# A change to a kernel

A Trainium2 kernel in Tile for eight cores. Each change is traced through the code before it is run; then its result is given, and at the end why.

## The inputs

From the reference program:

~~~python
kernel_name = 'mk_xattn_ffn_d2_seqx_r8_6b52ad'
~~~

The reference program's inputs, by name, type and shape, before any split over the cores:

~~~text
x: bfloat16 [8, 128, 512]
ctx_4096: bfloat16 [8, 128, 512]
L0_xattn_Wt: bfloat16 [128, 128]
L0_xattn_Wp: bfloat16 [128, 128]
L0_xattn_Wg: bfloat16 [128, 128]
L0_xattn_Wz: bfloat16 [128, 16]
L0_xattn_gn_w: bfloat16 [128]
L0_xattn_gn_b: bfloat16 [128]
L0_ffn_weight_q: bfloat16 [512, 512]
L0_ffn_fp8_scales: bfloat16 [2048]
L0_ffn_bias: bfloat16 [512]
L1_xattn_Wq: bfloat16 [1536, 512]
L1_xattn_Wk: bfloat16 [384, 512]
L1_xattn_Wv: bfloat16 [384, 512]
L1_xattn_Wo: bfloat16 [512, 1536]
L1_ffn_kernel: bfloat16 [512, 512]
L1_ffn_bias: bfloat16 [512]
~~~

## The kernel

This version passes the check below.

~~~python
import math
from contextlib import ExitStack
import concourse.bass as bass
import concourse.tile as tile
from concourse import mybir
BF = mybir.dt.bfloat16
F16 = mybir.dt.float16
F32 = mybir.dt.float32
ALU = mybir.AluOpType
ACT = mybir.ActivationFunctionType
AX = mybir.AxisListType
ET = mybir.EngineType
MAGIC = 12582912.0
HB = 1536.0
def input_shard_spec():
    m = ("core_a", "core_b", "hbm")
    return {
        "x": (m, None, None),
        "ctx_4096": (m, None, None),
        "L1_xattn_Wq": (m, None),
        "L1_xattn_Wo": (m, None),
        "L1_ffn_kernel": (None, m),
    }
def kernel(tc, ins, outs):
    nc = tc.nc
    V, A, G, T, S = nc.vector, nc.scalar, nc.gpsimd, nc.tensor, nc.sync
    out = outs[0]
    es = ExitStack()
    with (
        tc.sbuf_pool(name="w", bufs=1) as wp,
        tc.sbuf_pool(name="wk", bufs=4) as sp,
        tc.psum_pool(name="pt", bufs=3) as ptp,
        tc.psum_pool(name="pm", bufs=2) as pmp,
        tc.psum_pool(name="pw", bufs=1) as pwp,
        tc.psum_pool(name="ps", bufs=2) as psp,
        tc.manual_schedule(engines={ET.PE, ET.DVE, ET.Activation, ET.Pool, ET.SP}),
    ):
        def sb(shape, dt, name):
            return wp.tile(shape, dt, name=name)
        def col(name, n=1):
            return wp.tile([128, n], F32, name=name)
        cs = sb([128, 512], BF, "cs")
        xs = sb([128, 512], BF, "xs")
        w0 = {n: sb([128, 128], BF, "n" + n) for n in ("Wp", "Wg", "Wt")}
        wz = sb([128, 16], BF, "wz")
        gnw = sb([128, 1], BF, "gnw")
        gnb = sb([128, 1], BF, "gnb")
        wqn = sb([128, 4, 512], BF, "wqn")
        fsc = sb([128, 4, 4], BF, "fsc")
        b0 = sb([128, 512], BF, "b0")
        b1 = sb([4, 512], BF, "b1")
        wkn = sb([128, 3, 512], BF, "wkn")
        wvn = sb([128, 3, 512], BF, "wvn")
        wqs = sb([96, 2, 512], BF, "wqs")
        wos = sb([128, 768], BF, "wos")
        kns = sb([128, 4, 64], BF, "kns")
        wqt = sb([128, 4, 2, 96], BF, "wqt")
        wot = sb([128, 12, 64], BF, "wot")
        wom = sb([128, 12], F32, "wom")
        womT = sb([128, 8, 12], F32, "womT")
        kdt = sb([128, 4, 64], BF, "kdt")
        wqT = sb([128, 8, 4 * 2 * 96], BF, "wqT")
        woT = sb([128, 8, 12 * 64], BF, "woT")
        kd = sb([128, 8, 4 * 64], BF, "kd")
        evs = [sb([128, 8, 256], BF, f"every{i}") for i in range(2)]
        cc = es.enter_context(tc.collective(replica_groups=[list(range(8))],
                                            shared_outs=[wqT[:], womT[:], woT[:], kd[:], evs[0][:], evs[1][:]], sems=6))
        S.dma_start(out=cs[:], in_=ins["ctx_4096"][0])
        A.dma_start(out=wz[:], in_=ins["L0_xattn_Wz"][:, :])
        A.dma_start(out=w0["Wg"][:], in_=ins["L0_xattn_Wg"][:, :])
        S.dma_start(out=xs[:], in_=ins["x"][0])
        S.dma_start(out=w0["Wp"][:], in_=ins["L0_xattn_Wp"][:, :])
        A.dma_start(out=w0["Wt"][:], in_=ins["L0_xattn_Wt"][:, :])
        nc.scalar.preload_act_table_set("natural_log_exp_and_others")
        S.dma_start(out=fsc[:], in_=ins["L0_ffn_fp8_scales"][:].rearrange("(b p k) -> p b k", p=128, k=4))
        S.dma_start(out=wqn[:], in_=ins["L0_ffn_weight_q"][:, :].rearrange("(b p) k -> p b k", p=128))
        S.dma_start(out=gnw[:], in_=ins["L0_xattn_gn_w"][:].rearrange("(p o) -> p o", o=1))
        S.dma_start(out=wqs[:], in_=ins["L1_xattn_Wq"][:, :].rearrange("(b p) k -> p b k", p=96))
        for h in range(2):
            S.dma_start(out=wos[64 * h:64 * h + 64, :], in_=ins["L1_xattn_Wo"][:, 768 * h:768 * h + 768])
        S.dma_start(out=b0[:], in_=ins["L0_ffn_bias"][:].rearrange("(o n) -> o n", o=1).to_broadcast([128, 512]))
        S.dma_start(out=wkn[:], in_=ins["L1_xattn_Wk"][:, :].rearrange("(b p) k -> p b k", p=128))
        S.dma_start(out=wvn[:], in_=ins["L1_xattn_Wv"][:, :].rearrange("(b p) k -> p b k", p=128))
        wzb = sb([128, 8, 16], BF, "wzb")
        idf = sb([128, 128], F32, "idf")
        gm = sb([128, 8, 16], F32, "gm")
        idb = sb([128, 128], BF, "idb")
        idh = sb([128, 128], F16, "idh")
        wrm = sb([128, 512], BF, "wrm")
        o512 = sb([128, 2], BF, "o512")
        eps = col("eps")
        hb16 = col("hb16")
        vv = sb([128, 2, 4, 97], BF, "vv")
        b4 = sb([128, 512], BF, "b4")
        q4 = sb([128, 128], BF, "q4")
        V.memset(wrm[:], 1.0)
        V.memset(eps[:], 1e-5)
        V.memset(o512[:], 0.0)
        V.memset(o512[0:64, 0:1], 1.0 / 512.0)
        V.memset(o512[64:128, 1:2], 1.0 / 512.0)
        V.memset(hb16[:], HB)
        V.memset(vv[:, :, :, 96:97], 1.0)
        V.memset(b4[:], 0.0)
        V.memset(q4[:], 0.0)
        G.memset(idf[:], 0.0)
        G.affine_select(out=idf[:], in_=idf[:], compare_op=ALU.not_equal, fill=1.0, base=0,
                        pattern=[[-1, 128]], channel_multiplier=1)
        G.memset(gm[:], 1.0 / 16.0)
        G.affine_select(out=gm[:], in_=gm[:], compare_op=ALU.is_ge, fill=0.0, base=0,
                        pattern=[[-16, 8], [0, 16]], channel_multiplier=1)
        G.affine_select(out=gm[:], in_=gm[:], compare_op=ALU.is_ge, fill=0.0, base=15,
                        pattern=[[16, 8], [0, 16]], channel_multiplier=-1)
        G.tensor_tensor(wzb[:], gm[:], wz[:].unsqueeze(1).to_broadcast([128, 8, 16]), ALU.mult)
        G.dma_start(out=gnb[:], in_=ins["L0_xattn_gn_b"][:].rearrange("(p o) -> p o", o=1))
        G.dma_start(out=kns[:], in_=ins["L1_ffn_kernel"][:, :].rearrange("(b p) f -> p b f", p=128))
        G.dma_start(out=b1[:], in_=ins["L1_ffn_bias"][:].rearrange("(o n) -> o n", o=1).to_broadcast([4, 512]))
        V.tensor_copy(idb[:], idf[:])
        V.tensor_copy(idh[:], idf[:])
        gmf = gm[:].rearrange("p a b -> p (a b)")
        def flat(t):
            return t[:].rearrange("p a b -> p (a b)")
        dm = pwp.tile([128, 512], F32, name="pw")
        def warm(n, t=None):
            for _ in range(n):
                T.matmul((t or dm)[:], lhsT=wrm[:, :128], rhs=wrm[:], start=True, stop=True)
        def warm_s(n):
            for _ in range(n):
                T.matmul(dm[:, :128], lhsT=wrm[:, :128], rhs=wrm[:, :128], start=True, stop=True)
        def tr(srcs, dt=BF):
            p = ptp.tile([128, 1024], dt, name="ptp")
            for i, s in enumerate(srcs):
                T.transpose(p[:, i * 128:(i + 1) * 128], s, (idb if dt is BF else idh)[:])
            return p
        nsc = -1.0 / math.sqrt(96.0)
        def bcast(dst, src, j):
            return cc.remote_dma_broadcast_einops(dst[:], src, remote_sem=cc.sems[j], repeat="R p f -> S p R f")
        junk = sb([128, 512], BF, "junk")
        sc_j = sb([128, 512], BF, "scj")
        warm(4)
        cst = col("cst", 6)
        cmv = col("cmv", 2)
        st = col("xst", 6)
        mv = col("xmv", 2)
        csc = sb([128, 512], BF, "csc")
        cmb = sb([128, 1], BF, "cmb")
        wgT = sb([128, 128], BF, "wgT")
        wzT = sb([128, 128], BF, "wzT")
        uT = sb([128, 128], BF, "uT")
        wpT = sb([128, 128], BF, "wpT")
        gsb = sb([128, 512], F32, "gsb")
        xh = sb([128, 512], BF, "xh")
        lx = col("lx")
        rx = col("rx")
        warm_s(5)
        V.bn_stats(cst[:], cs[:])
        V.bn_aggr(cmv[:], cst[:])
        V.bn_stats(st[:], xs[:])
        pz_ = tr([flat(wzb)])
        V.tensor_copy(wzT[:], pz_[:, :128])
        V.tensor_scalar(csc[:], cs[:], cmv[:, 0:1], None, ALU.subtract)
        V.bn_aggr(mv[:], st[:])
        p = tr([w0["Wg"][:]])
        A.copy(wgT[:], p[:, :128])
        V.tensor_copy(cmb[:], cmv[:, 0:1])
        A.activation(lx[:], mv[:, 1:2], ACT.Ln, bias=eps[:])
        p = tr([w0["Wp"][:]])
        warm_s(2)
        pz = psp.tile([128, 128], F32, name="ps")
        T.matmul(pz[:], lhsT=w0["Wt"][:], rhs=wzT[:], start=True, stop=True)
        V.tensor_copy(wpT[:], p[:, :128])
        A.copy(uT[:], pz[:])
        A.activation(rx[:], lx[:], ACT.Exp, scale=-0.5)
        pgg = pmp.tile([128, 512], F32, name="pm")
        T.matmul(pgg[:], lhsT=wgT[:], rhs=cs[:], start=True, stop=True)
        warm_s(1)
        fs32 = col("fs32", 4)
        V.tensor_copy(fs32[:], fsc[:, 2, :])
        V.tensor_scalar(xh[:], xs[:], mv[:, 0:1], rx[:], ALU.subtract, ALU.mult)
        A.copy(gsb[:], pgg[:])
        pwq = ptp.tile([128, 4, 2, 96], BF, name="ptp")
        def q_tr(d):
            for b in range(2):
                T.transpose(pwq[:, d, b, :], wqs[:, b, d * 128:(d + 1) * 128], idb[:96, :96])
        pu = psp.tile([128, 512], F32, name="ps")
        T.matmul(pu[:], lhsT=uT[:], rhs=csc[:], start=True, stop=True)
        pp = pmp.tile([128, 512], F32, name="pm")
        pub = pmp.tile([128, 1], F32, name="pm")
        T.matmul(pub[:], lhsT=uT[:], rhs=cmb[:], start=True, stop=True)
        T.matmul(pp[:], lhsT=wpT[:], rhs=xh[:], start=True, stop=True)
        wd = sb([128, 4, 4, 128], BF, "wd")
        def wd_block(b, eng, k0=0, k1=4):
            eng.tensor_tensor(wd[:, b, k0:k1], wqn[:, b, k0 * 128:k1 * 128].rearrange("p (k c) -> p k c", k=k1 - k0),
                              fsc[:, b, k0:k1].unsqueeze(2).to_broadcast([128, k1 - k0, 128]), ALU.mult)
        umv = col("umv", 4)
        V.memset(umv[:, 1:2], 0.0)
        xsc = sb([128, 512], F32, "xsc")
        G.tensor_tensor(xsc[:], xs[:], csc[:], ALU.add)
        A.activation(sc_j[:], pu[:], ACT.Square, scale=1.0 / math.sqrt(512.0), accum_out=umv[:, 2:3])
        arow = col("arow")
        V.tensor_copy(umv[:, 0:1], pub[:])
        V.tensor_scalar(umv[:, 3:4], umv[:, 0:1], umv[:, 0:1], None, ALU.mult)
        gnw32 = col("gnw32")
        V.scalar_tensor_tensor(junk[:], pp[:], 1.0, gsb[:], ALU.mult, ALU.mult, accum_out=arow[:])
        wd_block(0, G)
        wd_block(1, G)
        def wd2(k):
            A.activation(wd[:, 2, k, :], wqn[:, 2, k * 128:(k + 1) * 128], ACT.Copy, scale=fs32[:, k:k + 1])
        wd2(0)
        warm(2)
        cT = sb([128, 4, 128], BF, "cT")
        pa_ = pmp.tile([128, 1], F32, name="pm")
        pg = psp.tile([128, 2], F32, name="ps")
        T.matmul(pg[:], lhsT=gmf, rhs=umv[:, 0:4:3], start=True, stop=False)
        T.matmul(pg[:], lhsT=gmf, rhs=umv[:, 1:3], start=False, stop=True)
        T.matmul(pa_[:], lhsT=gmf, rhs=arow[:], start=True, stop=True)
        pc = pwp.tile([128, 1024], BF, name="pw")
        for i in range(4):
            T.transpose(pc[:, i * 128:(i + 1) * 128], cs[:, i * 128:(i + 1) * 128], idb[:])
        for d in range(4):
            q_tr(d)
        pom = pmp.tile([128, 12], F32, name="pm")
        for i in range(6):
            T.matmul(pom[:].rearrange("p (h i) -> p i h", h=2)[:, i, :], lhsT=wos[:, i * 128:(i + 1) * 128],
                     rhs=o512[:], start=True, stop=True)
        gs = col("gs", 4)
        at = col("at", 6)
        A.activation(gs[:, 2:3], pg[:, 0:1], ACT.Square)
        wd2(1)
        A.activation(at[:, 0:1], pa_[:], ACT.Square, scale=256.0)
        wd_block(3, V, 0, 2)
        V.tensor_scalar(gs[:, 3:4], pg[:, 1:2], gs[:, 2:3], 0.0, ALU.subtract, ALU.max)
        base = sb([128, 512], F32, "base")
        V.tensor_scalar(base[:], xsc[:], mv[:, 0:1], None, ALU.subtract)
        wd_block(3, V, 2, 4)
        V.tensor_scalar(gnw32[:], gnw[:], 256.0, None, ALU.mult)
        A.activation(at[:, 1:2], at[:, 0:1], ACT.Ln, scale=gs[:, 3:4], bias=eps[:])
        A.activation(at[:, 2:3], at[:, 1:2], ACT.Exp, scale=-0.5)
        al = col("al")
        V.scalar_tensor_tensor(al[:], pa_[:], at[:, 2:3], gnw32[:], ALU.mult, ALU.mult)
        x1b = sb([128, 512], BF, "x1b")
        V.scalar_tensor_tensor(x1b[:], pu[:], al[:], base[:], ALU.mult, ALU.add)
        base2 = sb([128, 512], F32, "base2")
        G.tensor_tensor(base2[:], base[:], b0[:], ALU.add)
        wd2(2)
        wd2(3)
        A.copy(wom[:], pom[:])
        inc_m = bcast(womT, wom[:], 5)
        A.activation(wqt[:].rearrange("p a b c -> p (a b c)"), pwq[:].rearrange("p a b c -> p (a b c)"), ACT.Copy, scale=nsc)
        inc_q = bcast(wqT, wqt[:].rearrange("p a b c -> p (a b c)"), 0)
        wkT = sb([128, 4, 384], BF, "wkT")
        wvT = sb([128, 4, 384], BF, "wvT")
        kT = sb([96, 4, 256], BF, "kT")
        kvs = [(dst, src[:, b, d * 128:(d + 1) * 128]) for dst, src in ((wkT, wkn), (wvT, wvn))
               for d in range(4) for b in range(3)]
        def kv_tr(j):
            return tr([s for _, s in kvs[j * 8:j * 8 + 8]])
        def kv_ev(j, p):
            if j == 0:
                A.copy(flat(wkT)[:, 0:1024], p[:])
            elif j == 1:
                V.tensor_copy(flat(wkT)[:, 1024:1536], p[:, :512])
                A.copy(flat(wvT)[:, 0:512], p[:, 512:])
            else:
                A.copy(flat(wvT)[:, 512:1536], p[:])
        def k_mm(xT, j, hs, eng=None, hold=False):
            pk = pmp.tile([96, 4, 128], F32, name="pm") if j else psp.tile([96, 4, 128], F32, name="ps")
            for i, h in enumerate(hs):
                for d in range(4):
                    T.matmul(pk[:, i, :], lhsT=wkT[:, d, h * 96:(h + 1) * 96], rhs=xT[:, d, :],
                             start=d == 0, stop=d == 3)
            def ev():
                (V.tensor_copy if eng is V else A.copy)(kT[:, hs[0]:hs[-1] + 1, j * 128:(j + 1) * 128], pk[:, :len(hs), :])
            if hold:
                return ev
            ev()
        pvs = []
        def vv_ev(eng=V):
            pv, j = pvs.pop()
            (A.copy if eng is A else V.tensor_copy)(vv[:, j, :, 0:96], pv[:])
        def vv_mm(xT, j, eng, ev=True):
            pv = pmp.tile([128, 4, 96], F32, name="pm") if j else psp.tile([128, 4, 96], F32, name="ps")
            for d in range(4):
                T.matmul(pv[:].rearrange("p a b -> p (a b)"), lhsT=xT[:, d, :], rhs=wvT[:, d, :], start=d == 0, stop=d == 3)
            pvs.append((pv, j))
            if ev:
                vv_ev(eng)
        wdT = sb([128, 4, 512], BF, "wdT")
        pwd = [ptp.tile([128, 2, 4, 128], BF, name="ptp") for _ in range(2)]
        for bs_ in ((0, 2, 3), (1,)):
            for k2 in range(2):
                for b in bs_:
                    for k in range(2):
                        T.transpose(pwd[k2][:, k, b, :], wd[:, b, k2 * 2 + k, :], idb[:])
        A.copy(wdT[:, 0:2, :].rearrange("p a b -> p (a b)"), pwd[0][:].rearrange("p a b c -> p (a b c)"))
        V.tensor_copy(wdT[:, 2:4, :].rearrange("p a b -> p (a b)"), pwd[1][:].rearrange("p a b c -> p (a b c)"))
        p0 = pmp.tile([128, 1024], BF, name="pm")
        po_ = pmp.tile([128, 12, 64], BF, name="pm")
        def wo_tr(a, b):
            for i in range(a, b):
                T.transpose(po_[:].rearrange("p (h i) r -> p i h r", h=2)[:, i], wos[:, i * 128:(i + 1) * 128], idb[:])
        pass
        p = tr([x1b[:, i * 128:(i + 1) * 128] for i in range(4)])
        x1T = sb([128, 4, 128], BF, "x1T")
        V.tensor_copy(flat(x1T), p[:, :512])
        V.tensor_copy(gs[:, 0:1], pg[:, 0:1])
        for i in range(8):
            T.transpose(p0[:, i * 128:(i + 1) * 128], kvs[i][1], idb[:])
        wo_tr(0, 1)
        py = psp.tile([128, 512], F32, name="ps")
        for k in range(4):
            T.matmul(py[:], lhsT=x1T[:, k, :], rhs=wdT[:, k, :], start=k == 0, stop=k == 3)
        ssq = col("ssq", 3)
        A.activation(sc_j[:], x1b[:], ACT.Square, accum_out=ssq[:, 0:1])
        A.activation(ssq[:, 1:2], ssq[:, 0:1], ACT.Ln, scale=1.0 / 512, bias=eps[:])
        r1 = col("r1")
        A.activation(r1[:], ssq[:, 1:2], ACT.Exp, scale=-0.5)
        A.copy(flat(cT), pc[:, :512])
        U16 = mybir.dt.uint16
        kab = sb([128, 4, 64], BF, "kab")
        km = sb([128, 3, 64], BF, "km")
        am = wp.tile([64, 3], F32, name="am")
        kt = sb([128, 4, 64], F32, "kt")
        dg = wp.tile([128, 128], F32, name="dg")
        onf = wp.tile([128, 128], F32, name="onf")
        G.memset(onf[:], 1.0)
        G.memset(dg[:], 0.0)
        kR = sb([128, 2, 64], F32, "kR")
        def kq_a0():
            V.tensor_scalar(kab[:].bitcast(U16), kns[:].bitcast(U16), 0x7FFF, None, ALU.bitwise_and)
            V.tensor_tensor(km[:, 1:3, :], kab[:, 0:2, :], kab[:, 2:4, :], ALU.max)
            V.tensor_tensor(km[:, 0, :], km[:, 1, :], km[:, 2, :], ALU.max)
        def kq_a1():
            pk_ = ptp.tile([128, 128], BF, name="ptp")
            T.transpose(pk_[:], km[:, 0:2, :].rearrange("p a b -> p (a b)"), idb[:])
            V.tensor_reduce(am[:, 0:1], pk_[:64], axis=AX.X, op=ALU.max)
            V.tensor_scalar(am[:, 1:2], am[:, 0:1], 1e-30, 1.0 / 127.0, ALU.max, ALU.mult)
        def kq_a2():
            V.reciprocal(am[:, 2:3], am[:, 1:2])
            for j in range(2):
                G.tensor_scalar(dg[:64, j * 64:j * 64 + 64], idf[:64, :64], am[:, 1 + j:2 + j], 0.0, ALU.mult, ALU.add)
        def kq_b():
            pR = ptp.tile([128, 128], F32, name="ptp")
            T.matmul(pR[:], lhsT=onf[:], rhs=dg[:], start=True, stop=True)
            A.copy(kR[:].rearrange("p a b -> p (a b)"), pR[:])
            G.tensor_tensor(kt[:], kns[:], kR[:, 1, :].unsqueeze(1).to_broadcast([128, 4, 64]), ALU.mult)
            G.tensor_scalar(kt[:], kt[:], 1.0, MAGIC, ALU.mult, ALU.add)
            G.tensor_scalar(kt[:], kt[:], -MAGIC, 1.0, ALU.add, ALU.mult)
            G.tensor_tensor(kdt[:], kt[:], kR[:, 0, :].unsqueeze(1).to_broadcast([128, 4, 64]), ALU.mult)
        x1p = sb([128, 512], F32, "x1p")
        V.scalar_tensor_tensor(x1p[:], pu[:], al[:], base2[:], ALU.mult, ALU.add)
        kq_a0()
        kv_ev(0, p0)
        p1 = kv_tr(1)
        p2 = kv_tr(2)
        wo_tr(1, 6)
        x2 = sb([128, 512], F32, "x2")
        bmv = col("bmv", 6)
        V.scalar_tensor_tensor(x2[:], py[:], r1[:], x1p[:], ALU.mult, ALU.add, accum_out=bmv[:, 2:3])
        V.tensor_copy(flat(wkT)[:, 1024:1536], p1[:, :512])
        V.tensor_scalar(bmv[:, 3:4], bmv[:, 2:3], bmv[:, 2:3], -1.0 / (512.0 * 512.0), ALU.mult, ALU.mult)
        V.tensor_scalar(bmv[:, 0:1], bmv[:, 2:3], 1.0 / 512, None, ALU.mult)
        V.tensor_scalar(bmv[:, 4:5], bmv[:, 3:4], eps[:], None, ALU.add)
        A.activation(sc_j[:], x2[:], ACT.Square, accum_out=bmv[:, 5:6])
        l2 = col("l2")
        r2 = col("r2")
        A.activation(l2[:], bmv[:, 5:6], ACT.Ln, scale=1.0 / 512, bias=bmv[:, 4:5])
        A.activation(r2[:], l2[:], ACT.Exp, scale=-0.5)
        V.tensor_copy(flat(wvT)[:, 0:512], p1[:, 512:])
        kq_a1()
        kc_ev = k_mm(cT, 0, [0, 1, 2, 3], None, True)
        A.copy(flat(wvT)[:, 512:1536], p2[:])
        bq = sb([4, 512], F32, "bq")
        bh = sb([4, 512], BF, "bh")
        bl = sb([4, 512], BF, "bl")
        bs = sb([4, 3], F32, "bs")
        def kw_bias(i):
            if i == 0:
                V.tensor_reduce(bs[:, 2:3], b1[:], axis=AX.X, op=ALU.max, apply_absolute_value=True)
                return
            V.tensor_scalar(bs[:, 0:1], bs[:, 2:3], 1e-30, 1.0 / 32767.0, ALU.max, ALU.mult)
            V.reciprocal(bs[:, 1:2], bs[:, 0:1])
            G.tensor_scalar(bq[:], b1[:], bs[:, 1:2], MAGIC, ALU.mult, ALU.add)
            G.tensor_scalar(bq[:], bq[:], -MAGIC, bs[:, 0:1], ALU.add, ALU.mult)
            G.tensor_copy(bh[:], bq[:])
            G.tensor_scalar(bl[:], bh[:], idf[:4, 1:2], 0.0, ALU.mult, ALU.add)
            G.tensor_tensor(b4[:4], bq[:], bl[:], ALU.subtract)
        x2h = sb([128, 512], BF, "x2h")
        x2l = sb([128, 512], BF, "x2l")
        x2d = sb([128, 512], F32, "x2d")
        nm2 = col("nm2")
        V.tensor_scalar(nm2[:], bmv[:, 2:3], -1.0 / 512, None, ALU.mult)
        G.tensor_scalar(x2h[:], x2[:], 1.0, nm2[:], ALU.mult, ALU.add)
        G.tensor_tensor(x2d[:], x2[:], x2h[:], ALU.subtract)
        G.tensor_scalar(x2l[:], x2d[:], 1.0, nm2[:], ALU.mult, ALU.add)
        x2n = sb([128, 512], BF, "x2n")
        xT2 = sb([128, 4, 128], BF, "xT2")
        pxs = []
        pv0 = psp.tile([128, 4, 96], F32, name="ps")
        def pv_mm(d):
            T.matmul(pv0[:].rearrange("p a b -> p (a b)"), lhsT=cT[:, d, :], rhs=wvT[:, d, :], start=d == 0, stop=d == 3)
        for j in range(2):
            h = slice(256 * j, 256 * j + 256)
            V.tensor_scalar(x2n[:, h], x2[:, h], bmv[:, 0:1], r2[:], ALU.subtract, ALU.mult)
            pxs.append(tr([x2n[:, i * 128:(i + 1) * 128] for i in range(2 * j, 2 * j + 2)]))
            if j == 0:
                pv_mm(0)
        kq_a2()
        V.tensor_copy(flat(xT2)[:, 0:256], pxs[0][:, :256])
        A.copy(flat(xT2)[:, 256:512], pxs[1][:, :256])
        pv_mm(1)
        pv_mm(2)
        kc_ev()
        pvs.append((pv0, 0))
        cc.wait_inc(cc.sems[5], inc_m, acquire=[womT[:]])
        wobm = col("wobm", 12)
        V.tensor_reduce(wobm[:], womT[:].rearrange("p r k -> p k r"), axis=AX.X, op=ALU.add)
        cc.wait_inc(cc.sems[0], inc_q, acquire=[wqT[:]])
        R = col("R", 4)
        G.tensor_tensor(R[:, 0:1], umv[:, 0:1], gs[:, 0:1], ALU.subtract)
        G.tensor_tensor(R[:, 0:1], R[:, 0:1], al[:], ALU.mult)
        G.tensor_tensor(R[:, 1:2], mv[:, 0:1], gnb[:], ALU.add)
        G.tensor_tensor(R[:, 1:2], R[:, 1:2], cmv[:, 0:1], ALU.add)
        G.tensor_tensor(R[:, 2:3], R[:, 1:2], R[:, 0:1], ALU.add)
        qT = sb([96, 16, 128], BF, "qT")
        osb = sb([128, 16, 96], BF, "osb")
        of = flat(osb)
        oT = sb([128, 12, 128], BF, "oT")
        mn = col("mn", 16)
        rs = col("rs", 16)
        def q_half(g, u, eng):
            pq = ptp.tile([96, 2, 128], F32, name="ptp")
            for i in range(2):
                h = g * 4 + u * 2 + i
                for d in range(4):
                    o = (d * 2 + h % 2) * 96
                    T.matmul(pq[:, i, :], lhsT=wqT[:, h // 2, o:o + 96], rhs=xT2[:, d, :], start=d == 0, stop=d == 3)
            (V.tensor_copy if eng is V else A.copy)(qT[:, g * 4 + u * 2:g * 4 + u * 2 + 2, :], pq[:])
        def q_mm(g, eng=None):
            pq = pmp.tile([96, 4, 128], F32, name="pm")
            for i in range(4):
                h = g * 4 + i
                for d in range(4):
                    o = (d * 2 + h % 2) * 96
                    T.matmul(pq[:, i, :], lhsT=wqT[:, h // 2, o:o + 96], rhs=xT2[:, d, :], start=d == 0, stop=d == 3)
            (V.tensor_copy if eng is V else A.copy)(qT[:, g * 4:g * 4 + 4, :], pq[:])
        Ps, PTs = {}, {}
        def s_half(g, u, mid=None):
            if u == 0:
                Ps[g] = sp.tile([128, 4, 256], BF, name="P")
            ps = psp.tile([128, 2, 256], F32, name="ps")
            for i in range(2):
                T.matmul(ps[:, i, :], lhsT=qT[:, g * 4 + u * 2 + i, :], rhs=kT[:, g, :], start=True, stop=True)
            h0 = g * 4 + u * 2
            V.tensor_reduce(mn[:, h0:h0 + 2], ps[:], axis=AX.X, op=ALU.min)
            if mid:
                mid()
            for i in range(2):
                A.activation(Ps[g][:, u * 2 + i, :], ps[:, i, :], ACT.Exp, bias=mn[:, h0 + i:h0 + i + 1], scale=-1.0)
        def s_mm(g):
            s_half(g, 0)
            s_half(g, 1)
        def p_tr(g, both=False):
            P = Ps[g]
            PT = sp.tile([128, 8, 128], BF, name="PT")
            hv = [(i, s) for i in range(4) for s in range(2)]
            if both:
                for e, h in ((V.tensor_copy, 0), (A.copy, 4)):
                    p = tr([P[:, i, s * 128:(s + 1) * 128] for i, s in hv[h:h + 4]])
                    e(flat(PT)[:, h * 128:h * 128 + 512], p[:, :512])
            else:
                p = tr([P[:, i, s * 128:(s + 1) * 128] for i, s in hv])
                V.tensor_copy(flat(PT), p[:])
            PTs[g] = PT
        def v_mm(g, mid=None):
            PT = PTs[g]
            po = pmp.tile([128, 4, 97], F32, name="pm")
            for i in range(4):
                for s in range(2):
                    T.matmul(po[:, i, :], lhsT=PT[:, i * 2 + s, :], rhs=vv[:, s, g, :], start=s == 0, stop=s == 1)
            V.reciprocal(rs[:, g * 4:g * 4 + 4], po[:, :, 96])
            if mid:
                mid()
            V.tensor_tensor(osb[:, g * 4:g * 4 + 4, :], po[:, :, 0:96],
                            rs[:, g * 4:g * 4 + 4].unsqueeze(2).to_broadcast([128, 4, 96]), ALU.mult)
        def o_tr(g):
            p = tr([of[:, i * 128:(i + 1) * 128] for i in range(3 * g, 3 * g + 3)])
            A.copy(oT[:, 3 * g:3 * g + 3, :].rearrange("p a b -> p (a b)"), p[:, :384])
        def w_mm(g):
            for j in range(2):
                for k in range(3 * g, 3 * g + 3):
                    T.matmul(pw[j][:, :256].rearrange("p (r n) -> p r n", r=4), lhsT=oT[:, k, :],
                             rhs=woT[:, 4 * j:4 * j + 4, k * 64:(k + 1) * 64], start=False, stop=k == 11)
        pk0 = pmp.tile([96, 128], F32, name="pm")
        for d in range(4):
            if d == 2:
                pv_mm(3)
            T.matmul(pk0[:], lhsT=wkT[:, d, 0:96], rhs=xT2[:, d, :], start=d == 0, stop=d == 3)
        V.tensor_copy(kT[:, 0, 128:256], pk0[:])
        vv_ev(A)
        V.tensor_tensor(wot[:], po_[:], wobm[:].unsqueeze(2).to_broadcast([128, 12, 64]), ALU.subtract)
        inc_o = bcast(woT, flat(wot), 1)
        q_half(0, 0, A)
        q_half(0, 1, V)
        HV = (slice(0, 256), slice(256, 512))
        pw = [pwp.tile([128, 257], F32, name="pw")]
        V.memset(pw[0][:, 256:257], 127e-30)
        def res_mm(j, lo):
            T.matmul(pw[j][:, :256], lhsT=idb[:], rhs=(x2l if lo else x2h)[:, HV[j]], start=not lo, stop=False)
        s_half(0, 0)
        k_mm(xT2, 1, [1], A)
        s_half(0, 1)
        q_half(1, 0, V)
        q_half(1, 1, V)
        k_mm(xT2, 1, [2, 3], V)
        s_half(1, 0, kq_b)
        inc_k = bcast(kd, flat(kdt), 2)
        s_half(1, 1)
        p_tr(0)
        q_half(2, 0, V)
        q_half(2, 1, V)
        kw_bias(0)
        q_half(3, 0, A)
        s_half(2, 0, lambda: q_half(3, 1, A))
        s_half(2, 1)
        kw_bias(1)
        p_tr(1)
        vv_mm(xT2, 1, A)
        s_half(3, 0)
        res_mm(0, 0)
        res_mm(0, 1)
        s_half(3, 1)
        v_mm(0)
        pw.append(psp.tile([128, 256], F32, name="ps"))
        p_tr(2, True)
        v_mm(1)
        res_mm(1, 0)
        res_mm(1, 1)
        o_tr(0)
        p_tr(3, True)
        v_mm(2)
        cc.wait_inc(cc.sems[1], inc_o, acquire=[woT[:]])
        cc.wait_inc(cc.sems[2], inc_k, acquire=[kd[:]])
        w_mm(0)
        o_tr(1)
        v_mm(3)
        wob = sb([128, 12], BF, "wob")
        V.tensor_copy(wob[:], wobm[:])
        o_tr(2)
        w_mm(1)
        o_tr(3)
        w_mm(2)
        w_mm(3)
        pm3 = pmp.tile([128, 1], F32, name="pm")
        for k in range(12):
            T.matmul(pm3[:], lhsT=oT[:, k, :], rhs=wob[:, k:k + 1], start=k == 0, stop=k == 11)
        c = col("c", 16)
        ca = col("ca", 5)
        cb = col("cb")
        cb2 = col("cb2")
        dm2 = psp.tile([128, 512], F32, name="ps")
        warm(5, dm2)
        pf = [pmp.tile([128, 257], F32, name="pm")]
        V.memset(pf[0][:, 256:257], 127e-30)
        V.tensor_reduce(c[:, 4:5], pw[0][:], axis=AX.X, op=ALU.max, apply_absolute_value=True)
        A.activation(sc_j[:, :256], pw[0][:, :256], ACT.Square, accum_out=ca[:, 0:1])
        A.activation(cb2[:], ca[:, 0:1], ACT.Identity, scale=1.0 / 512, bias=eps[:])
        V.tensor_reduce(c[:, 5:6], pw[1][:], axis=AX.X, op=ALU.max, apply_absolute_value=True)
        A.activation(sc_j[:, 256:], pw[1][:, :256], ACT.Square, accum_out=cb[:])
        V.tensor_scalar(c[:, 6:7], c[:, 4:5], c[:, 5:6], 1.0 / 127.0, ALU.max, ALU.mult)
        V.reciprocal(c[:, 7:8], c[:, 6:7])
        xr = sb([128, 512], F16, "xr")
        V.tensor_scalar(xr[:, HV[0]], pw[0][:, :256], c[:, 7:8], HB, ALU.mult, ALU.add)
        A.activation(xr[:, HV[1]], pw[1][:, :256], ACT.Identity, scale=c[:, 7:8], bias=hb16[:])
        A.activation(ca[:, 1:2], cb[:], ACT.Ln, scale=1.0 / 512, bias=cb2[:])
        A.activation(ca[:, 2:3], ca[:, 1:2], ACT.Exp, scale=0.5)
        A.activation(q4[:, 0:2], ca[:, 2:3].to_broadcast([128, 2]), ACT.Copy, scale=c[:, 7:8])
        xT3 = sb([128, 4, 128], BF, "xT3")
        for j in range(2):
            p = tr([xr[:, i * 128:(i + 1) * 128] for i in range(2 * j, 2 * j + 2)], F16)
            V.tensor_scalar(flat(xT3)[:, HV[j]], p[:, :256], HB, None, ALU.subtract)
        pf.append(pmp.tile([128, 256], F32, name="pm"))
        def f_mm(j, ks):
            for k in ks:
                T.matmul(pf[j][:, :256].rearrange("p (r n) -> p r n", r=4), lhsT=xT3[:, k, :],
                         rhs=kd[:, 4 * j:4 * j + 4, k * 64:(k + 1) * 64], start=k == 0, stop=False)
        def f_bias(j):
            T.matmul(pf[j][:, :256], lhsT=qr[:], rhs=b4[:, HV[j]], start=False, stop=True)
        f_mm(0, (0, 1))
        pq4 = ptp.tile([128, 128], BF, name="ptp")
        T.transpose(pq4[:], q4[:], idb[:])
        qr = sb([128, 128], BF, "qr")
        A.copy(qr[:], pq4[:])
        A.activation(ca[:, 4:5], ca[:, 1:2], ACT.Exp, scale=-0.5)
        A.activation(ca[:, 3:4], ca[:, 4:5], ACT.Copy, scale=c[:, 6:7])
        f_mm(0, (2, 3))
        f_mm(1, (0, 1))
        f_bias(0)
        f_mm(1, (2, 3))
        f_bias(1)
        V.tensor_scalar(R[:, 3:4], pm3[:], bmv[:, 0:1], R[:, 2:3], ALU.add, ALU.add)
        x3p = sb([128, 512], F32, "x3p")
        for j in range(2):
            A.activation(x3p[:, HV[j]], pw[j][:, :256], ACT.Identity, bias=R[:, 3:4])
        ym = col("ym", 6)
        for j in range(2):
            V.tensor_reduce(ym[:, j:j + 1], pf[j][:], axis=AX.X, op=ALU.max, apply_absolute_value=True)
        V.tensor_scalar(ym[:, 3:4], ym[:, 0:1], ym[:, 1:2], 1.0 / 127.0, ALU.max, ALU.mult)
        V.reciprocal(ym[:, 2:3], ym[:, 3:4])
        V.tensor_scalar(ym[:, 4:5], ym[:, 3:4], ca[:, 3:4], None, ALU.mult)
        yr = sb([128, 512], mybir.dt.int8, "yr")
        V.tensor_scalar(yr[:, HV[0]], pf[0][:, :256], ym[:, 2:3], None, ALU.mult)
        A.activation(yr[:, HV[1]], pf[1][:, :256], ACT.Copy, scale=ym[:, 2:3])
        incs = []
        for j in range(2):
            mine = sb([128, 256], BF, f"mine{j}")
            V.scalar_tensor_tensor(mine[:], yr[:, HV[j]], ym[:, 4:5], x3p[:, HV[j]], ALU.mult, ALU.add)
            incs.append(bcast(evs[j], mine[:], 3 + j))
        def store(j):
            for r in range(2):
                (S if r else A).dma_start(out=out[4 * r:4 * r + 4, :, HV[j]].rearrange("r p f -> p r f"),
                                          in_=evs[j][:, 4 * r:4 * r + 4, :])
        for j in range(2):
            cc.wait_inc(cc.sems[3 + j], incs[j], acquire=[evs[j][:]])
            if j == 1:
                es.close()
            store(j)
~~~

## The check

Each version is built for the chip and then run in the instruction-level simulator with its race detector on. The run must end, and the outputs must be finite and agree with the reference within bounds. A version can fail by a data race, a semaphore race, a deadlock, NaN or inf, wrong values, a read of memory that it has not written, or a refusal by the build. The simulator fills memory that was never written with NaN and refuses most reads of bytes that still belong to an earlier tile. Tile gives a tile its slot at its first write; tiles of one tag take their slots in the order in which the code first writes them, while other ready work may be reordered; a deadlock over slots is found when the kernel is built.

## Change 1, to the kernel above

~~~diff
--- before.py
+++ after.py
@@ -206,6 +206,7 @@
         def wd2(k):
             A.activation(wd[:, 2, k, :], wqn[:, 2, k * 128:(k + 1) * 128], ACT.Copy, scale=fs32[:, k:k + 1])
         wd2(0)
+        wd2(1)
         warm(2)
         cT = sb([128, 4, 128], BF, "cT")
         pa_ = pmp.tile([128, 1], F32, name="pm")
@@ -218,14 +219,10 @@
             T.transpose(pc[:, i * 128:(i + 1) * 128], cs[:, i * 128:(i + 1) * 128], idb[:])
         for d in range(4):
             q_tr(d)
-        pom = pmp.tile([128, 12], F32, name="pm")
-        for i in range(6):
-            T.matmul(pom[:].rearrange("p (h i) -> p i h", h=2)[:, i, :], lhsT=wos[:, i * 128:(i + 1) * 128],
-                     rhs=o512[:], start=True, stop=True)
         gs = col("gs", 4)
         at = col("at", 6)
         A.activation(gs[:, 2:3], pg[:, 0:1], ACT.Square)
-        wd2(1)
+        wd2(2)
         A.activation(at[:, 0:1], pa_[:], ACT.Square, scale=256.0)
         wd_block(3, V, 0, 2)
         V.tensor_scalar(gs[:, 3:4], pg[:, 1:2], gs[:, 2:3], 0.0, ALU.subtract, ALU.max)
@@ -241,7 +238,21 @@
         V.scalar_tensor_tensor(x1b[:], pu[:], al[:], base[:], ALU.mult, ALU.add)
         base2 = sb([128, 512], F32, "base2")
         G.tensor_tensor(base2[:], base[:], b0[:], ALU.add)
-        wd2(2)
+        wdT = sb([128, 4, 512], BF, "wdT")
+        pwd = [ptp.tile([128, 2, 4, 128], BF, name="ptp") for _ in range(2)]
+        def wd_tr(b, k2):
+            for k in range(2):
+                T.transpose(pwd[k2][:, k, b, :], wd[:, b, k2 * 2 + k, :], idb[:])
+        for b in (0, 2, 3):
+            wd_tr(b, 0)
+        pom = pmp.tile([128, 12], F32, name="pm")
+        for i in range(6):
+            T.matmul(pom[:].rearrange("p (h i) -> p i h", h=2)[:, i, :], lhsT=wos[:, i * 128:(i + 1) * 128],
+                     rhs=o512[:], start=True, stop=True)
+        for b in (0, 3, 2):
+            wd_tr(b, 1)
+        wd_tr(1, 0)
+        wd_tr(1, 1)
         wd2(3)
         A.copy(wom[:], pom[:])
         inc_m = bcast(womT, wom[:], 5)
@@ -284,13 +295,6 @@
             pvs.append((pv, j))
             if ev:
                 vv_ev(eng)
-        wdT = sb([128, 4, 512], BF, "wdT")
-        pwd = [ptp.tile([128, 2, 4, 128], BF, name="ptp") for _ in range(2)]
-        for bs_ in ((0, 2, 3), (1,)):
-            for k2 in range(2):
-                for b in bs_:
-                    for k in range(2):
-                        T.transpose(pwd[k2][:, k, b, :], wd[:, b, k2 * 2 + k, :], idb[:])
         A.copy(wdT[:, 0:2, :].rearrange("p a b -> p (a b)"), pwd[0][:].rearrange("p a b c -> p (a b c)"))
         V.tensor_copy(wdT[:, 2:4, :].rearrange("p a b -> p (a b)"), pwd[1][:].rearrange("p a b c -> p (a b c)"))
         p0 = pmp.tile([128, 1024], BF, name="pm")
~~~

### Trace

Step 1. The diff, in order.
- Hunk 1: `wd2(1)` is added after `wd2(0)`; ACT writes `wd[:, 2, 1, :]` earlier, from `wqn` and `fs32[:, 1:2]`.
- Hunk 2: the `pom` allocation and its six matmuls leave this place; the ACT call there, `wd2(1)`, becomes `wd2(2)`.
- Hunk 3: the old `wd2(2)` goes. `wdT`, `pwd` (two tiles of tag `ptp`), the helper `wd_tr`, sixteen transposes split in two parts and the `pom` block between them now stand before `wd2(3)`.
- Hunk 4: the old `wdT`, `pwd` and transpose loop are removed; the two evacuations into `wdT` stay.
No semaphore or collective line changes.

Step 2. Hunk 1. `wd2(1)` reads `fs32[:, 1:2]`, written by `V.tensor_copy(fs32[:], fsc[:, 2, :])` above, and `wqn[:, 2, 128:256]`, loaded by DMA. Its output `wd[:, 2, 1, :]` overlaps neither `wd_block(0, G)` nor `wd_block(1, G)`. Its ACT neighbours are `wd2(0)` before and the Square into `gs[:, 2:3]` after. Neither touches these bytes.

Step 3. Hunk 2. `wd2(2)` between the two Squares writes `wd[:, 2, 2, :]` with `fs32[:, 2:3]`, also already written. The remaining call is `wd2(3)`, whose place in the text is after the whole new PE block. The ACT sequence over block 2 is therefore 0, 1, 2, then 3.

Step 4. Does taking the tag `ptp` earlier make a slot cycle? The tag has 3 slots. First writes in order: `pz_` (slot 0), the Wg transpose (1), the Wp transpose (2), `pwq` (0, after `wzT` is copied), `pwd[0]` (1, after `wgT`), `pwd[1]` (2, after `wpT`). Those copies stand far above. The next `ptp` tile is the `x1b` transpose, which takes `pwq`'s slot after the `wqt` activation. That activation stands on ACT before it in the text and waits for the four `q_tr` calls, issued earlier on PE. `pwd` was next after `pwq` in the old text too, so the order within the tag is unchanged.

Step 5. Does moving `pom` upset tag `pm`, with 2 slots? Order: `pgg` 0, `pp` 1, `pub` 0, `pa_` 1, `pom` 0, then `p0` 1, `po_` 0. `pom` needs the read of `pub` by `V.tensor_copy(umv[:, 0:1], pub[:])`, earlier on DVE. `p0` needs `pa_` released by `al`, which DVE reaches without PE work from the new block. `po_` needs `A.copy(wom[:], pom[:])`. On PE all of `pom` is issued before `p0` and `po_`. The order of the tag is the same as before.

Step 6. Capacity and operand forms. `pwd` is [128, 2, 4, 128] bf16: 2·4·128·2 = 2048 bytes, one bank. The pools hold 3 + 2 + 1 + 2 = 8 banks, unchanged. Each transpose writes 128 contiguous bf16 from a multiple of 256 bytes, so the pairs the Trainium skill describes for 2-byte transposes are aligned words. `wdT` has only moved its declaration.

Step 7. Run `wd_tr` by hand. Its body is `T.transpose(pwd[k2][:, k, b, :], wd[:, b, k2 * 2 + k, :], idb[:])` for k = 0, 1.
- First call `wd_tr(0, 0)`: reads `wd[:, 0, 0]` and `wd[:, 0, 1]`, from `wd_block(0, G)`.
- `wd_tr(2, 0)`: reads `wd[:, 2, 0]` and `wd[:, 2, 1]`, from `wd2(0)` and `wd2(1)`, both above.
- `wd_tr(3, 0)`: reads `wd[:, 3, 0:2]`, from `wd_block(3, V, 0, 2)`, above.
- `wd_tr(0, 1)`: reads `wd[:, 0, 2:4]`, from `wd_block(0, G)`.
- `wd_tr(3, 1)`: reads `wd[:, 3, 2:4]`, from `wd_block(3, V, 2, 4)`, above.
- `wd_tr(2, 1)`: k = 0 reads `wd[:, 2, 2]`, from the moved `wd2(2)`; k = 1 reads `wd[:, 2, 3]`.
- Last, `wd_tr(1, 0)` and `wd_tr(1, 1)`: read block 1, from `wd_block(1, G)`.

Step 8. Who writes `wd[:, 2, 3, :]` before `wd_tr(2, 1)`? The calls that write `wd` are `wd_block(0, G)`, `wd_block(1, G)`, `wd_block(3, V, 0, 2)`, `wd_block(3, V, 2, 4)` and the four `wd2`. No `wd_block(2, ...)` exists and no memset covers `wd`. The only writer of index [2, 3] is `wd2(3)`, and the text has `wd_tr(1, 1)` and then `wd2(3)`. So the transpose of [2, 3] precedes its one writer.

Step 9. Can the scheduling put `wd2(3)` first anyway? Dependencies come from the access history in the order the code issues instructions. When the transpose is recorded, [2, 3] has no earlier write, so it gets no wait on ACT for that block. When `wd2(3)` is recorded it overwrites bytes already read, which is a write-after-read: ACT has to wait for the transpose. The order is thus enforced in the wrong direction on every schedule, and it is not a race. In the removed loop, `wd_tr`'s equivalent stood after `wd2(3)`.

Step 10. Could that write-after-read close a cycle? ACT at `wd2(3)` waits for PE at `wd_tr(2, 1)`. PE before that point needs `wd2(0)` to `wd2(2)`, Pool's block 0, DVE's block 3 and the `pub` read, all of which stand ahead of `wd2(3)`. PE needs nothing from ACT beyond `wd2(2)` there, so no cycle results. The pool slot of `wd` already exists through its earlier writes, so the tile itself is allocated; only those 256 bytes per partition are unfilled. Pool `w` has `bufs=1` and the name `wd` occurs once, so no earlier `wd` data can stand there.

Step 11. What follows from the read. Memory never written is NaN. The transpose carries [2, 3] into `pwd[1][:, 1, 2, :]`; `V.tensor_copy(wdT[:, 2:4, :]...)` takes it into `wdT[:, 3, 256:384]`; the `py` matmul with k = 3 makes columns 256 to 383 NaN; `x2` adds `py` and would carry it to the output. The NaN is a consequence of the earlier read.

Step 12. Ranking. Slots, banks and operand forms close. One fault stands, certain on every schedule: `wd_tr(2, 1)` with k = 1 reads `wd[:, 2, 3, :]` before `wd2(3)` writes it. The forecast is a failure by a read of never-written memory, with NaN in the output as its next sign if the read itself is let through.

Verdict before the run: it reads memory that it has not written, or goes out of bounds (chance of passing: 2 in 100).

### Result

The version produced NaN or inf.

~~~text
concourse.bass_interp.WorkerFailure: Worker process crashed during simulation: 1 (exit code 1), 2 (exit code 1), 3 (exit code 1), 4 (exit code 1), 5 (exit code 1), 6 (exit code 1), 7 (exit code 1), 8 (exit code 1)
Worker 1 raised bass_rust.NonfiniteError: ptp_313 has 16384 nan elements, 12.5%
(The other workers' errors are in this exception's `raised`, and on stderr.)
~~~

## Trying a fix

Steps 7 to 9 found it: `ptp_313`, likely `pwd[1]`, holds 128 · 1024 = 131072 elements; the 16384 NaN are one 128 by 128 block, 12.5%. The repair has to put `wd2(3)` before `wd_tr(2, 1)`. No other `wd` read precedes its writer.

~~~diff
--- before.py
+++ after.py
@@ -250,9 +250,9 @@
             T.matmul(pom[:].rearrange("p (h i) -> p i h", h=2)[:, i, :], lhsT=wos[:, i * 128:(i + 1) * 128],
                      rhs=o512[:], start=True, stop=True)
+        wd2(3)
         for b in (0, 3, 2):
             wd_tr(b, 1)
         wd_tr(1, 0)
         wd_tr(1, 1)
-        wd2(3)
         A.copy(wom[:], pom[:])
         inc_m = bcast(womT, wom[:], 5)
~~~

With the write recorded first, the transpose of [2, 3] waits for ACT. `wd2(3)` needs only `wqn` and `fs32`, and the calls ahead of it on ACT need nothing from the second group of transposes, so the new wait closes no cycle. ACT's own order is unchanged, since no ACT call stood between the two places. Slots, banks and counts stay as they were. A fault hidden by the NaN is the small remaining risk. Chance of passing: 96 in 100.

The patched version passed the check.

The run confirms that the patched version passes in the simulator; it was not run on a chip. The patch cures the fault: the last block is now written before it is read, and the read waits for it. It adds no order beyond that need and keeps the earlier transposes, the moved `pom` block and the earlier `wd2(1)` and `wd2(2)`. No run tested any of these hunks alone.

## Why change 1 failed

Tile derives the order of accesses to a tile from the order in which the code issues them, so a read is made to wait for a write only if the code issued that write before it. In the first kernel the whole transpose loop stood after the four `wd2` calls, and that placement alone protected block 2.

On a chip the harm is real by the code: the transpose takes whatever bytes lay there, and `wdT[:, 3, 256:384]` and then `py` get wrong weights. A chip run is not run.

The trace in hindsight. The cause in the trace was right, but the failure was reported as NaN and not as a refused read, so the kind named in the verdict was not the one reported.

One phrase in step 12 did not hold: "NaN in the output as its next sign". The run stopped at a PSUM tile, before any output.

Step 5 also has a wrong order: it puts `pp` before `pub`, but a slot is given at the first write, and the code issues the `pub` matmul before the `pp` matmul. By first writes the tag runs `pgg`, `pub`, `pp`, `pa_`, `pom`, so with the slots taken in turn `pom` follows `pp`, after its read into `arow`, and not `pub`. That read also stands ahead of `pom`, so the step's conclusion is not harmed.

The patched version keeps the other moves, so its pass settles the slot questions of steps 4 and 5 for the build and simulator. It does not test the cycle of step 10, because it removes the write-after-read of `wd2(3)` which that step examines. No second fault showed.

To carry over. When a block of reads is hoisted above some of its per-index producer calls, list every index the hoisted loop reads and check that every call whose write to that index the read needs still stands before it in the order in which the code issues them.
